# A change to a kernel

A Trainium2 kernel in raw Bass. Each change is traced through the code before it is run; then its result is given, and at the end why.

## The inputs

From the reference program:

~~~python
kernel_name = 'mk_xattn_seq_d1_seqx_r4_0bd340'
~~~

The reference program's inputs, by name, type and shape:

~~~text
x: float32 [8, 112, 256]
ctx_1024: float32 [8, 375, 256]
L0_xattn_W_qkv: float32 [768, 256]
L0_xattn_b_qkv: float32 [768]
L0_xattn_W_o: float32 [256, 256]
L0_xattn_b_o: float32 [256]
L0_xattn_ln_gamma: float32 [256]
L0_xattn_ln_beta: float32 [256]
~~~

## The kernel

This version passes the check below. Parts that the changes do not touch are left out, as marked.

~~~python
from contextlib import ExitStack
import numpy as np
import concourse.bass as bass
from concourse import mybir
F32 = mybir.dt.float32
F32R = mybir.dt.float32r
ACT = mybir.ActivationFunctionType
ALU = mybir.AluOpType
AX_X = mybir.AxisListType.X
B, Q, KV, D, H, DK = 8, 112, 375, 256, 16, 16
EPS = 1e-5
PART = 128
EC = D // PART
NC = 3
KC = KV // NC
KVP = KV + 1
NP = H // 2
NG = H // 4
UNITS = NG * NC
GB = 4
VW = DK + 1
SIDES = 2 * DK
KROW = NP * KVP
Q_STACKS = ((0, 1), (1, 1 + GB), (1 + GB, B))
NQ = len(Q_STACKS)
HP = NP // 2
SPREAD = PART // SIDES
PRODUCTS = ((0, 0), (0, 1), (1, 0))
AHEAD = 3
# ... lines 30 to 39 stand in the diff
EARLY_HEADS = 14
# ... lines 41 to 47 stand in the diff
M1_JOBS = [("K", 0, 1), ("V", 0, 1), ("Q", 1, 1), ("K", 2, 1), ("MT", 0, 1), ("V", 2, 1), ("Q", 2, 1)]
for _i in range(B - AHEAD):
# ... lines 50 to 58 left out
    M0_JOBS.append(("V", _i + AHEAD, 0))
    M1_JOBS.append(("V", _i + AHEAD, 1))
M0_JOBS += [("OT", 4), ("MT", 6), ("OT", 5), ("OT", 6), ("OT_HALF", 0), ("ONT_HALF", 0)]
# ... lines 62 to 68 stand in the diff
    _h = MAX_HEADS[-1].stop if MAX_HEADS else EARLY_HEADS
    _i, _u = divmod(_n, UNITS)
    MAX_HEADS.append(range(_h, min(B * H, _h + (FIRST_HEADS[_i] if _i < len(FIRST_HEADS) else HEADS)[_u])))
assert MAX_HEADS[-1].stop == B * H
def build(nc, x_nat, xT, ctxT, wT, woT, b_cols, bv_cols, b_o, gamma, beta, out):
    ctx = ExitStack()
    with ctx:
        def sb(name, shape, dt=F32):
            return ctx.enter_context(nc.sbuf_tensor(name, shape, dt))
# ... lines 78 to 81 left out
        p_tile = pw[:, :].rearrange("p (r j q) -> p r j q", r=PR, j=4)
        w_hl = [sb(f"w_hl{s}", [PART, EC, 3 * D], F32R) for s in range(2)]
        wo = sb("wo", [PART, EC, D])
        x_space = sb("x_space", [PART, B * D])
        x_raw = x_space[:, 0:EC * B * Q].rearrange("p (e n) -> p e n", e=EC)
        xb = x_space[0:Q, :].rearrange("q (b d) -> q b d", b=B)
        k_stack = [sb(f"k_stack{i}", [PART, NP, KVP], F32R) for i in range(3)]
# ... lines 89 to 102 stand in the diff
        bv = sb("bv", [PART, EC])
        bo_rows = sb("bo_rows", [Q, D])
        g_rows = sb("g_rows", [Q, D])
        be_rows = sb("be_rows", [Q, D])
# ... lines 107 to 116 stand in the diff
        z = [sb(f"z{i}", [Q, D]) for i in range(2)]
        stats = sb("stats", [Q, 6])
        mv = [sb(f"mv{i}", [Q, 2]) for i in range(2)]
        var_eps = sb("var_eps", [Q, 1])
        minus_half = sb("minus_half", [Q, 1])
# ... lines 122 to 126 left out
        mx_bank = [bank(f"mx_bank{i}") for i in range(MR)]
        pv_bank = bank("pv_bank")
# ... lines 129 to 133 left out
        q_in = [[sem(f"q_in{k}_{side}") for side in range(2)] for k in range(NQ)]
        k_in = [[sem(f"k_in{i}_{t}") for t in range(2)] for i in range(3)]
        shift_in = [sem(f"shift_in{i}") for i in range(2)]
        half_in = [sem(f"half_in{t}") for t in range(2)]
        stored = [sem(f"stored{i}") for i in range(2)]
        w_hi, w_lo, wv_lo, x_hi, x_lo = sem("w_hi"), sem("w_lo"), sem("wv_lo"), sem("x_hi"), sem("x_lo")
# ... lines 140 to 143 left out
        q_clear = [sem(f"q_clear{k}") for k in range(NQ)]
        v_ones, bv_ready = sem("v_ones"), sem("bv_ready")
        m_full = [sem(f"m_full{i}") for i in range(len(JOBS))]
        q_hi, q_lo, k_hi, k_lo = sem("q_hi"), sem("q_lo"), sem("k_hi"), sem("k_lo")
        k_taken = sem("k_taken")
        v_ready = sem("v_ready")
        max_full, max_read = sem("max_full"), sem("max_read")
        neg_hi, neg_ready, shift_ready = sem("neg_hi"), sem("neg_ready"), sem("shift_ready")
        st_full, exp_done, pv_done = sem("st_full"), sem("exp_done"), sem("pv_done")
# ... lines 153 to 157 left out
        half_taken, half_norm, half_normT = sem("half_taken"), sem("half_norm"), sem("half_normT")
        last_scaled, last_ready = sem("last_scaled"), sem("last_ready")
        rstd_ready, y_ready, y_scaled, yo_ready = sem("rstd_ready"), sem("y_ready"), sem("y_scaled"), sem("yo_ready")
        W_ORDER = (1, 0, 2)
# ... lines 162 to 173 stand in the diff
        def q_stack_of(b):
            return [b0 <= b < b1 for b0, b1 in Q_STACKS].index(True)
        def m_job(*job):
            m = [job in jobs for jobs in JOBS].index(True)
            return m, JOBS[m].index(job)
# ... lines 179 to 191 left out
        def wait_full(eng, *job):
            m, n = m_job(*job)
            eng.wait_ge(m_full[m], n + 1)
            return m_bank[m]
        def q_pair(a):
            return 2 * (a % HP) + a // HP
        def q_parts(k):
            return q_first if k == 0 else q_hl
        def q_width(k):
# ... lines 201 to 228 stand in the diff
            wsrc = wT.rearrange("(e p) n -> p e n", p=PART)
            xsrc = xT.rearrange("(e p) n -> p e n", p=PART)
            csrc = ctxT.rearrange("(e p) b n -> p e b n", p=PART)
            def load_x(k):
                sp.dma_start(x_raw[:, :, q_rows(k)], xsrc[:, :, q_rows(k)]).then_inc(x_in[k], 16)
            def load_context(b):
                if b >= 2:
                    sp.wait_ge(c_lo, b - 1)
                sp.dma_start(c_raw[b % 2][:, :, 0:KV], csrc[:, :, b, :]).then_inc(c_in[b % 2], 16)
            def load_w(k):
                sp.dma_start(w_raw[:, :, k * D:(k + 1) * D], wsrc[:, :, k * D:(k + 1) * D]).then_inc(w_in[k], 16)
# ... lines 240 to 247 left out
            def stack_k(b, t):
                sp.wait_ge(k_hi, 2 * b + t + 1)
                sp.wait_ge(k_lo, 2 * b + t + 1)
                if b >= 3:
                    sp.wait_ge(st_full, UNITS * (b - 3) + UNITS // 2 * (t + 1))
                else:
                    sp.wait_ge(k_ones[b], 1)
                for slot, part in enumerate((0, 1, 0)):
                    last = SPREAD * (SIDES - 1) + slot
                    sp.dma_start(
                        k_stack[b % 3][slot:last + 1:SPREAD, HP * t:HP * (t + 1), :].rearrange("r a n -> r (a n)")
                        .bitcast(F32),
                        k_hl[b % 2][:, part, t, :].bitcast(F32)).then_inc(k_in[b % 3][t], 16)
            def store(b):
                if b < B - 1:
                    sp.wait_ge(yo_ready, b + 1)
                else:
# ... lines 265 to 278 stand in the diff
                    stack_k(i + AHEAD - 1, 1)
# ... lines 280 to 286 stand in the diff
                    stack_k(i + AHEAD, 0)
            for b in range(3, B):
                store(b)
            for i in range(2):
                sp.wait_ge(stored[i], 16 * (B // 2))
        @block.gpsimd
        def _(pool):
            nc.gpsimd.memset(q_stack[0][:].bitcast(F32), 0.0).then_inc(q_clear[0], 1)
            nc.gpsimd.memset(k_stack[0][:].bitcast(F32), 1.0).then_inc(k_ones[0], 1)
            nc.gpsimd.memset(k_stack[1][:].bitcast(F32), 1.0).then_inc(k_ones[1], 1)
            at = slice(2 * D, 3 * D)
            pool.wait_ge(w_hi, W_ORDER.index(2) + 1)
            nc.gpsimd.tensor_tensor(w_hl[1][:, :, at], w_raw[:, :, at], w_hl[0][:, :, at].bitcast(F32),
                                    op=ALU.subtract).then_inc(wv_lo, 1)
            nc.gpsimd.memset(ident[:, :], 0.0).then_inc(ident_clear, 1)
            pool.wait_ge(ident_clear, 1)
# ... lines 303 to 310 stand in the diff
                                        c_hl[b % 2][:, 0, :, :].bitcast(F32), op=ALU.subtract).then_inc(c_lo, 1)
# ... lines 312 to 322 stand in the diff
                pool.dma_start(tile[:], source.partition_broadcast(Q)).then_inc(const_in, 16)
            pool.wait_ge(x_lo, 3)
# ... lines 325 to 332 stand in the diff
                                        op=ALU.subtract).then_inc(k_lo, 1)
            def bias_into_x():
# ... lines 335 to 348 left out
            def scale_rows(b):
# ... lines 350 to 352 left out
                nc.gpsimd.tensor_scalar(yo[b % 2][:, :], z[b % 2][:, :], mv[b % 2][:, 0:1], rstd[:, 0:1],
                                        op0=ALU.subtract, op1=ALU.mult).then_inc(y_ready, 1)
                pool.wait_ge(y_ready, b + 1)
                nc.gpsimd.tensor_tensor(yo[b % 2][:, :], yo[b % 2][:, :], g_rows[:, :],
                                        op=ALU.mult).then_inc(y_scaled, 1)
                pool.wait_ge(y_scaled, b + 1)
# ... lines 359 to 371 stand in the diff
                    for t in range(2):
                        subtract_k(i + AHEAD, t)
# ... lines 374 to 378 left out
        def _(act):
            wsrc = wT.rearrange("(e p) n -> p e n", p=PART)
            def load_w(k):
                act.dma_start(w_raw[:, :, k * D:(k + 1) * D], wsrc[:, :, k * D:(k + 1) * D]).then_inc(w_in[k], 16)
            load_w(1)
# ... lines 384 to 390 stand in the diff
            def context_hi(b):
                act.wait_ge(c_in[b % 2], 16 * (b // 2 + 1))
# ... lines 393 to 395 left out
                    wait_full(act, "V", b - 2, 1)
                nc.scalar.copy(c_hl[b % 2][:, 0, :, :], c_raw[b % 2][:, :, :]).then_inc(c_hi, 1)
# ... lines 398 to 404 stand in the diff
                                     ACT.Identity,
                                     bias=bqk[:, t:t + 1]).then_inc(q_hi, 1)
            def k_hi_part(b, t):
                src = wait_full(act, "K", b, t)
# ... lines 409 to 412 left out
            def take_k(b, t):
                src = wait_full(act, "K", b, t)
                if b > AHEAD:
                    act.wait_ge(k_lo, 2 * (b - 1) + t + 1)
                nc.scalar.activation(k_full[:, t, :], src[:, 0:KVP], ACT.Identity,
                                     bias=bqk[:, 2 + t:3 + t]).then_inc(k_taken, 1)
            def v_part(b, n):
                src = wait_full(act, "V", b, n)
                if b >= VR:
# ... lines 422 to 430 stand in the diff
            x_hi_part(0)
            w_hi_part(0)
# ... lines 433 to 446 left out
                q_hi_part(1, t)
            v_part(1, 0)
# ... lines 449 to 463 stand in the diff
            context_hi(3)
            for t in range(2):
# ... lines 466 to 468 left out
            def take_o(b):
                act.wait_ge(pv_done, NG * (b + 1))
# ... lines 471 to 473 left out
                nc.scalar.copy(o_raw[b % 2][:, :], pv_bank[:, 0:NG * Q]).then_inc(o_raw_ready, 1)
            def take_half(k):
                b = B - 1
# ... lines 477 to 488 stand in the diff
            def take_o_norm_t(b, *job):
                src = wait_full(act, *job)
                if job[0] == "MT":
                    act.wait_ge(shift_ready, job[1] + 2)
                nc.scalar.copy(o_normT[b % 2][:, :, :],
                               src[:, 0:EC * Q].rearrange("p (k q) -> p k q", k=EC)).then_inc(o_normT_ready, 1)
            for i in range(B):
                for u in range(UNITS):
# ... lines 497 to 503 stand in the diff
                        ACT.Exp, scale=float(DK) ** -0.5).then_inc(exp_done, 1)
                    if u == 1 and i == 0:
                        stack_shift_half(1)
                    if u in (2, 3) and i == 0:
                        v_part(2, u - 2)
                    if u in (4, 5) and i == 0:
# ... lines 510 to 520 stand in the diff
                            take_o_norm_t(NORM_WITH[i + 1], "MT", i + 1)
                    if u == 5 and i == 5:
                        take_o_norm_t(3, "ONT", 3)
                    if u == 8 and i == B - 1:
# ... lines 525 to 533 stand in the diff
        @block.vector
        def _(dve):
            for i in range(2):
# ... lines 537 to 545 stand in the diff
                at = slice(k * D, (k + 1) * D)
                nc.vector.tensor_tensor(w_hl[1][:, :, at], w_raw[:, :, at], w_hl[0][:, :, at].bitcast(F32),
                                        op=ALU.subtract).then_inc(w_lo, 1)
            def context_lo(b):
                dve.wait_ge(c_hi, b + 1)
                nc.vector.tensor_tensor(c_hl[b % 2][:, 1, :, :], c_raw[b % 2][:, :, :],
                                        c_hl[b % 2][:, 0, :, :].bitcast(F32), op=ALU.subtract).then_inc(c_lo, 1)
            def q_lo_part(k, t):
                m, _ = m_job("Q", k, t)
                dve.wait_ge(q_hi, 2 * k + t + 1)
                n = Q_STACKS[k][1] - Q_STACKS[k][0]
                nc.vector.scalar_tensor_tensor(
# ... lines 558 to 560 left out
                    op0=ALU.add, op1=ALU.subtract).then_inc(q_lo, 1)
            def k_lo_part(b, t):
                m, _ = m_job("K", b, t)
                dve.wait_ge(k_hi, 2 * b + t + 1)
                nc.vector.scalar_tensor_tensor(
                    out=k_hl[b % 2][:, 1, t, :], in0=m_bank[m][:, 0:KVP], scalar=bqk[:, 2 + t:3 + t],
                    in1=k_hl[b % 2][:, 0, t, :].bitcast(F32), op0=ALU.add, op1=ALU.subtract).then_inc(k_lo, 1)
            def round_k(b, t):
                dve.wait_ge(k_taken, 2 * (b - AHEAD) + t + 1)
                dve.wait_ge(k_in[(b - 2) % 3][t], 48 * ((b - 2) // 3 + 1))
                nc.vector.tensor_copy(k_hl[b % 2][:, 0, t, :], k_full[:, t, :]).then_inc(k_hi, 1)
            def bias_rows():
                src = wait_full(dve, "BIAS")
                dve.wait_ge(const_in, 48)
                nc.vector.tensor_tensor(bo_rows[:, :], src[0:Q, 0:D], bo_rows[:, :], op=ALU.add).then_inc(bias_ready, 1)
# ... lines 576 to 585 left out
            for i in range(1, VR):
                nc.vector.memset(v_sb[i][:, :, :, DK:VW], 1.0).then_inc(v_ones, 1)
# ... lines 588 to 590 left out
            def head_max(n):
                b, h = n // H, n % H
                dve.wait_ge(max_full, n + 1)
                nc.vector.tensor_reduce(mx[b % 2][:, h % 2, q_pair(h // 2):q_pair(h // 2) + 1], mx_bank[n % MR][0:Q, 0:KV],
                                        axis=AX_X, op=ALU.max, negate=True).then_inc(max_read, 1)
# ... lines 596 to 619 stand in the diff
            def normalise(b):
                src = wait_full(dve, "OT", b)[0:Q, :].rearrange("p (h c) -> p h c", h=H)
                nc.vector.reciprocal(rden[:, :, :], src[:, :, DK:VW]).then_inc(rden_ready, 1)
# ... lines 623 to 626 left out
            def layer_norm(b):
                src = wait_full(dve, "OUT", b)
# ... lines 629 to 631 left out
                nc.vector.tensor_tensor(z[b % 2][:, :], src[0:Q, D:2 * D], xb[:, b, :], op=ALU.add).then_inc(z_ready, 1)
# ... lines 633 to 636 left out
            def take_bv():
                dve.wait_ge(bv_in, 32)
                for e in range(EC):
                    last = nc.vector.tensor_copy(bv_rows[:, e, :], bv[:, e:e + 1].to_broadcast([PART, Q]))
                last.then_inc(bv_ready, 1)
# ... lines 642 to 651 left out
            for i in range(B):
                for u in range(UNITS):
                    heads = MAX_HEADS[UNITS * i + u]
# ... lines 655 to 664 left out
                    if u == X1 and i == 1:
                        bias_rows()
                    if u == X1 and 3 <= i <= 5:
# ... lines 668 to 676 stand in the diff
                        normalise(i - 1)
# ... lines 678 to 685 left out
                    if u == 5 and i == B - 2:
                        nc.vector.memset(mx_bank[2][:, :], 0.0).then_inc(pv_clear, 1)
# ... lines 688 to 691 left out
            def normalise_half(k):
                src = wait_full(dve, "OT_HALF", k)[0:Q, 0:H // 2 * PART // 4].rearrange("p (h c) -> p h c", h=H // 2)
                at = slice(H // 2 * k, H // 2 * (k + 1))
                nc.vector.reciprocal(rden[:, at, :], src[:, :, DK:VW]).then_inc(rden_ready, 1)
# ... lines 696 to 713 left out
            nc.vector.scalar_tensor_tensor(out=yo[b % 2][:, :], in0=last, scalar=mv[b % 2][:, 0:1],
                                           in1=g_rows[:, :], op0=ALU.subtract, op1=ALU.mult).then_inc(last_scaled, 1)
# ... lines 716 to 720 left out
        def _(pe):
# ... lines 722 to 728 left out
            def project(dst, lhs, rhs, hi, rhs_lo, lhs_lo):
                for k, ((a, c), parts) in enumerate(zip(PRODUCTS, (hi, (rhs_lo,), (lhs_lo,)))):
                    for semaphore, count in parts:
                        pe.wait_ge(semaphore, count)
                    for e in range(EC):
                        last = nc.tensor.matmul(dst, lhs(a, e), rhs(c, e), start=(k + e == 0),
                                                stop=(k == len(PRODUCTS) - 1 and e == EC - 1))
                return last
            def w_split(k):
                return W_ORDER.index(k) + 1
# ... lines 739 to 745 stand in the diff
                project(dst[:, 0:KVP], lambda a, e: w_hl[a][:, e, D + t * PART:D + (t + 1) * PART],
                        lambda a, e: c_hl[b % 2][:, a, e, :],
                        ((c_hi, b + 1), (w_hi, w_split(1))), (c_lo, b + 1), (w_lo, w_split(1))).then_inc(full, 1)
            def v_project(b, c):
# ... lines 750 to 752 left out
                last = project(m_bank[m][0:KC, (c % 2) * D:(c % 2 + 1) * D],
# ... lines 754 to 756 left out
                if c != 0:
                    last.then_inc(m_full[m], 1)
            def scores_for_max(n):
                b, h = n // H, n % H
# ... lines 761 to 795 stand in the diff
                    if n >= 2:
                        pe.wait_ge(exp_done, n - 1)
                elif n < WIDE + len(wide_ring):
# ... lines 799 to 834 stand in the diff
                for g in range(NG):
                    last = nc.tensor.transpose(dst[0:Q, g * PART:(g + 1) * PART],
                                               o_raw[b % 2][:, g * Q:(g + 1) * Q], ident[:, :])
                last.then_inc(full, 1)
            def norm_columns(dst, b):
                pe.wait_ge(o_norm_ready, b + 1)
                flat = o_norm[b % 2][:, :, :].rearrange("q h d -> q (h d)")
                for k in range(EC):
                    last = nc.tensor.transpose(dst[:, k * Q:(k + 1) * Q], flat[:, k * PART:(k + 1) * PART],
                                               ident[0:Q, 0:Q])
                return last
            def transpose_o_norm(b):
                dst, full = claim("ONT", b)
                norm_columns(dst, b).then_inc(full, 1)
            def out_project(b):
                dst, full = claim("OUT", b)
                pe.wait_ge(o_normT_ready, b + 1)
                for k in range(EC):
                    last = nc.tensor.matmul(dst[0:Q, D:2 * D], o_normT[b % 2][:, k, :], wo[:, k, :],
                                            start=(k == 0), stop=(k == EC - 1))
# ... lines 855 to 861 stand in the diff
                                               ident[:, :])
                last.then_inc(full, 1)
            def residual():
                dst, _ = claim("OUT", B - 1)
                pe.wait_ge(max_read, B * H)
                pe.wait_ge(xb_ready, B)
                nc.tensor.matmul(dst[0:Q, D:2 * D], ident[0:Q, 0:Q], xb[:, B - 1, :], start=True, stop=False)
            def transpose_norm_half(k):
                dst, full = claim("ONT_HALF", k)
                pe.wait_ge(half_norm, k + 1)
                flat = o_norm[(B - 1) % 2][:, :, :].rearrange("q h d -> q (h d)")
                nc.tensor.transpose(dst[:, 0:Q], flat[:, k * PART:(k + 1) * PART], ident[0:Q, 0:Q]).then_inc(full, 1)
            def out_half(k):
                pe.wait_ge(half_normT, k + 1)
                m, _ = m_job("OUT", B - 1)
                last = nc.tensor.matmul(m_bank[m][0:Q, D:2 * D], o_normT[(B - 1) % 2][:, k, :], wo[:, k, :],
                                        start=False, stop=(k == 1))
                if k == 1:
                    last.then_inc(m_full[m], 1)
            def bias_of_values():
                pe.wait_ge(bv_ready, 1)
                dst, full = claim("BIAS")
                for e in range(EC):
                    last = nc.tensor.matmul(dst[0:Q, 0:D], bv_rows[:, e, :], wo[:, e, :], start=(e == 0),
# ... lines 886 to 900 left out
            for n in range(EARLY_HEADS):
                scores_for_max(n)
                if n in EARLY_JOBS:
# ... lines 904 to 906 left out
                    projects[kind](*at)
            pe.wait_ge(v_ready, 4)
            pe.wait_ge(pv_clear, 1)
            for i in range(B):
# ... lines 911 to 919 stand in the diff
                    if u == X1 and i == 1:
                        bias_of_values()
                    if u == X1 and 3 <= i <= 5:
# ... lines 923 to 939 left out
                    if u == UNITS - 1 and i == B - 1:
# ... lines 941 to 957 stand in the diff
            out_half(1)
def by_stack(a):
    rest = a.shape[1:]
    return a.reshape(2, 4, 2, DK, *rest).transpose(0, 2, 3, 1, *range(4, 4 + len(rest))).reshape(D, *rest)
# ... lines 962 to 987 left out
~~~

## The check

Each version is built for the chip and then run in the instruction-level simulator with its race detector on. The run must end, and the outputs must be finite and agree with the reference within bounds. A version can fail by a data race, a semaphore race, a deadlock, NaN or inf, wrong values, a read of memory that it has not written, or a refusal by the build. The simulator fills memory that was never written with NaN and refuses most reads of bytes that still belong to an earlier tile.

## Change 1, to the kernel above

~~~diff
--- before.py
+++ after.py
@@ -30,10 +30,11 @@
 VR = AHEAD + 1
 PR = 3 * NC
 MR = 3
-X1, X2, U_K = 1, 7, 3
-V_UNITS = ((11, 11, 11), (10, 11, 11), (9, 10, 11))
+Q1_SPLIT = 5
+X1, X2 = 1, 7
+U_K = (3, 5)
+U_V = ((11, 11, 11), (10, 11, 11), (9, 10, 11))
 HALF = UNITS // 2
-V_SLOT = (0, 2, 1)
 NORM_WITH = {3: 0, 4: 1, 5: 2, 6: 4, 7: 5}
 U_MT = (11, 9, X2, X2, X2, X2, 6)
 U_NEGATE = (10, 8, 6, 6, 6, 6, 5)
@@ -41,7 +42,7 @@
 EARLY_JOBS = {1: ("Q", 1, 0), 3: ("Q", 1, 1), 5: ("V", 1, 0), 7: ("V", 1, 1), 9: ("MT", 0, 0), 10: ("V", 1, 2),
               11: ("K", 2, 0), 13: ("K", 2, 1)}
 FIRST_JOBS = {1: (("MT", 0, 1), ("V", 2, 0)), 2: (("V", 2, 1),), 3: (("V", 2, 2),), 4: (("Q", 2, 0),), 5: (("Q", 2, 1),)}
-FIRST_K = 6
+FIRST_K = (6, 8)
 S0_JOBS = [("Q", 0, 0), ("K", 1, 0), ("V", 1, 0), ("MT", 0, 0)]
 S1_JOBS = [("Q", 0, 1), ("K", 1, 1), ("V", 1, 1)]
 M0_JOBS = [("K", 0, 0), ("V", 0, 0), ("Q", 1, 0), ("K", 2, 0), ("V", 2, 0), ("Q", 2, 0)]
@@ -62,7 +63,7 @@
 M1_JOBS += [("OUT", 2), ("ONT", 3), ("OUT", 3), ("OUT", 4), ("MT", 7), ("OUT", 5), ("ONT", 6), ("OUT", 6), ("OT_HALF", 1),
             ("ONT_HALF", 1)]
 JOBS = (M0_JOBS, M1_JOBS, S0_JOBS, S1_JOBS, [("OUT", B - 1)])
-HEADS = (1, 1, 3, 1, 1, 1, 1, 1, 3, 1, 1, 1)
+HEADS = (1, 1, 2, 1, 1, 1, 2, 1, 3, 1, 1, 1)
 FIRST_HEADS = ((2, 1, 2, 2, 2, 2, 2, 2, 2, 1, 1, 1), (2, 2, 2, 2, 2, 1, 2, 1, 2, 2, 2, 2))
 MAX_HEADS = []
 for _n in range(B * UNITS):
@@ -89,14 +90,12 @@
         c_raw = [sb(f"c_raw{i}", [PART, EC, KVP]) for i in range(2)]
         c_hl = [sb(f"c_hl{i}", [PART, 2, EC, KVP], F32R) for i in range(2)]
         k_hl = [sb(f"k_hl{i}", [PART, 2, 2, KVP], F32R) for i in range(2)]
+        k_full = sb("k_full", [PART, 2, KVP])
         q_first = sb("q_first", [PART, 2, 2, 1, Q], F32R)
         q_hl = sb("q_hl", [PART, 2, 2, GB, Q], F32R)
-        q_stack = [sb("q_stack0", [PART, 2, NP, 1, Q], F32R)] + [sb(f"q_stack{k}", [PART, NP, b1 - b0, Q], F32R)
-                                                                 for k, (b0, b1) in enumerate(Q_STACKS) if k > 0]
-        x_hl_last = sb("x_hl_last", [PART, 2, EC, Q_STACKS[2][1] * Q - Q_STACKS[2][0] * Q], F32R)
-        x_hl_early = (q_stack[2][:, :, :, :].rearrange("p a b q -> p (a b q)")[:, 0:2 * EC * Q_STACKS[2][0] * Q]
-                      .rearrange("p (s e n) -> p s e n", s=2, e=EC))
-        k_full = sb("k_full", [PART, 2, KVP])
+        q_stack = [sb(f"q_stack{k}", [PART, 2, NP, b1 - b0, Q], F32R) for k, (b0, b1) in enumerate(Q_STACKS)]
+        x_hl = (q_stack[2][:, :, :, :, :].rearrange("p s a b q -> p (s a b q)")[:, 0:2 * EC * B * Q]
+                .rearrange("p (s e n) -> p s e n", s=2, e=EC))
         v_sb = [sb(f"v_sb{i}", [PART, NC, H, VW]) for i in range(VR)]
         ident = sb("ident", [PART, PART])
         bqk = sb("bqk", [PART, 4])
@@ -107,10 +106,10 @@
         mx = [sb(f"mx{i}", [Q, 2, NP]) for i in range(2)]
         neg_m = [sb(f"neg_m{i}", [Q, 2, 2, NP], F32R) for i in range(2)]
         shift = [sb(f"shift{i}", [2 * 2 * NP, Q], F32R) for i in range(2)]
-        neg_half = [sb(f"neg_half{t}", [Q, 2, 2, HP], F32R) for t in range(2)]
-        shift_half = sb("shift_half", [2 * NP, Q], F32R)
         o_raw = [sb(f"o_raw{i}", [PART, NG * Q]) for i in range(2)]
         bv_rows = o_raw[1][:, 0:EC * Q].rearrange("p (e q) -> p e q", e=EC)
+        neg_half = [sb(f"neg_half{t}", [Q, 2, 2, HP], F32R) for t in range(2)]
+        shift_half = [sb(f"shift_half{t}", [2 * NP, Q], F32R) for t in range(2)]
         rden = sb("rden", [Q, H, 1])
         o_norm = [sb(f"o_norm{i}", [Q, H, DK]) for i in range(2)]
         o_normT = [sb(f"o_normT{i}", [PART, EC, Q]) for i in range(2)]
@@ -162,12 +161,7 @@
         WIDE = UNITS * (B - 2) + HALF
         wide_ring = st_bank + mx_bank[0:1]
         def pv_of(b, g):
-            return mx_bank[2] if b == B - 1 and g == NG // 2 else pv_bank
-        def unit_of(b, half, c, side):
-            return UNITS * b + HALF * half + 2 * c + 1 - side
-        def x_hl(k):
-            return (x_hl_last[:, :, :, :] if k == 2 else
-                    x_hl_early[:, :, :, Q_STACKS[k][0] * Q:Q_STACKS[k][1] * Q])
+            return pv_bank if b < B - 1 or g < NG // 2 else mx_bank[2]
         def st_of(n):
             return st_bank[n % 2] if n < WIDE else wide_ring[(n - WIDE) % len(wide_ring)]
         WARM = 4
@@ -201,28 +195,19 @@
             return (Q_STACKS[k][1] - Q_STACKS[k][0]) * Q
         def q_rows(k):
             return slice(Q_STACKS[k][0] * Q, Q_STACKS[k][1] * Q)
-        def stack_first_q(queue, side):
-            queue.wait_ge(q_hi, 2)
-            queue.wait_ge(q_lo, 2)
-            queue.wait_ge(q_clear[0], 1)
+        def stack_q(queue, k, side):
+            n = Q_STACKS[k][1] - Q_STACKS[k][0]
+            queue.wait_ge(q_hi, 2 * k + 2)
+            queue.wait_ge(q_lo, 2 * k + 2)
+            queue.wait_ge(q_clear[k], 2 if k == 1 else 1)
             for slot, part in enumerate((0, 0, 1)):
                 first = SPREAD * DK * side + slot
-                to = q_stack[0][first:first + SPREAD * (DK - 1) + 1:SPREAD, side, :, :, :]
+                to = q_stack[k][first:first + SPREAD * (DK - 1) + 1:SPREAD, side, :, :, :]
                 at = 64 * side
                 queue.dma_start(
                     to.rearrange("d a b q -> d a (b q)").bitcast(F32),
-                    q_first[at:at + 64, part, :, :, :].rearrange("r t b q -> r t (b q)").bitcast(F32)
-                ).then_inc(q_in[0][side], 16)
-        def stack_q(queue, k):
-            n = Q_STACKS[k][1] - Q_STACKS[k][0]
-            queue.wait_ge(q_hi, 2 * k + 2)
-            queue.wait_ge(q_lo, 2 * k + 2)
-            queue.wait_ge(q_clear[k], 1)
-            for slot, part in enumerate((0, 0, 1)):
-                to = q_stack[k][slot:slot + SPREAD * (SIDES - 1) + 1:SPREAD, :, :, :]
-                queue.dma_start(
-                    to.rearrange("d a b q -> d a (b q)").bitcast(F32),
-                    q_hl[:, part, :, 0:n, :].rearrange("r t b q -> r t (b q)").bitcast(F32)).then_inc(q_in[k][0], 16)
+                    q_parts(k)[at:at + 64, part, :, 0:n, :].rearrange("r t b q -> r t (b q)").bitcast(F32)
+                ).then_inc(q_in[k][side], 16)
         block = ctx.enter_context(nc.Block())
         @block.sync
         def _(sp):
@@ -265,14 +250,15 @@
                     sp.wait_ge(last_ready, 1)
                 sp.dma_start(out[b], yo[b % 2][:, :]).then_inc(stored[b % 2], 16)
             stack_k(0, 0)
-            stack_first_q(sp, 0)
+            stack_q(sp, 0, 0)
             stack_k(0, 1)
             load_context(3)
             for t in range(2):
                 stack_k(1, t)
-            stack_q(sp, 1)
-            stack_k(2, 0)
-            stack_k(2, 1)
+            for side in range(2):
+                stack_q(sp, 1, side)
+            for t in range(2):
+                stack_k(2, t)
             load_context(4)
             for i in range(B):
                 if i >= 1 and i + AHEAD - 1 < B:
@@ -280,7 +266,8 @@
                 if i + AHEAD + 2 < B:
                     load_context(i + AHEAD + 2)
                 if i == 1:
-                    stack_q(sp, 2)
+                    for side in range(2):
+                        stack_q(sp, 2, side)
                 if 3 <= i <= 5:
                     store(i - 3)
                 if i + AHEAD < B:
@@ -303,8 +290,9 @@
             nc.gpsimd.affine_select(out=ident[:, :], in_=ident[:, :], compare_op=ALU.not_equal, fill=1.0,
                                     base=0, pattern=[[-1, PART]], channel_multiplier=1).then_inc(ident_ready, 1)
             nc.gpsimd.memset(minus_half[:, :], -0.5).then_inc(half_ready, 1)
-            stack_first_q(pool, 1)
-            nc.gpsimd.memset(q_stack[1][:, :, :, :].bitcast(F32), 0.0).then_inc(q_clear[1], 1)
+            stack_q(pool, 0, 1)
+            nc.gpsimd.memset(q_stack[1][:, 0, Q1_SPLIT:NP, :, :].bitcast(F32), 0.0)
+            nc.gpsimd.memset(q_stack[1][:, 1, :, :, :].bitcast(F32), 0.0).then_inc(q_clear[1], 1)
             def context_lo(b):
                 pool.wait_ge(c_hi, b + 1)
                 nc.gpsimd.tensor_tensor(c_hl[b % 2][:, 1, :, :], c_raw[b % 2][:, :, :],
@@ -312,11 +300,12 @@
             pool.wait_ge(c_lo, 2)
             context_lo(2)
             nc.gpsimd.memset(k_stack[2][:].bitcast(F32), 1.0).then_inc(k_ones[2], 1)
-            context_lo(3)
             pool.wait_ge(x_lo, 2)
             pool.wait_ge(x_hi, 3)
-            nc.gpsimd.tensor_tensor(x_hl(2)[:, 1, :, :], x_raw[:, :, q_rows(2)], x_hl(2)[:, 0, :, :].bitcast(F32),
+            at = q_rows(2)
+            nc.gpsimd.tensor_tensor(x_hl[:, 1, :, at], x_raw[:, :, at], x_hl[:, 0, :, at].bitcast(F32),
                                     op=ALU.subtract).then_inc(x_lo, 1)
+            context_lo(3)
             for tile, source in ((bv, bv_cols), (wo, woT.rearrange("(e p) n -> p e n", p=PART))):
                 pool.dma_start(tile[:], source).then_inc(bv_in, 16)
             for tile, source in ((bo_rows, b_o), (g_rows, gamma), (be_rows, beta)):
@@ -325,8 +314,11 @@
             pool.dma_start(xb[:, :, :], x_nat.rearrange("b q d -> q b d")).then_inc(xb_in, 16)
             def clear_q():
                 for t in range(2):
-                    wait_full(pool, "Q", 1, t)
-                nc.gpsimd.memset(q_stack[2][:, :, :, :].bitcast(F32), 0.0).then_inc(q_clear[2], 1)
+                    wait_full(pool, "Q", 2, t)
+                for side in range(2):
+                    for a in range(NP):
+                        last = nc.gpsimd.memset(q_stack[2][:, side, a, :, :].bitcast(F32), 0.0)
+                last.then_inc(q_clear[2], 1)
             def subtract_k(b, t):
                 pool.wait_ge(k_hi, 2 * b + t + 1)
                 nc.gpsimd.tensor_tensor(k_hl[b % 2][:, 1, t, :], k_full[:, t, :], k_hl[b % 2][:, 0, t, :].bitcast(F32),
@@ -359,13 +351,13 @@
                 nc.gpsimd.tensor_tensor(yo[b % 2][:, :], yo[b % 2][:, :], be_rows[:, :],
                                         op=ALU.add).then_inc(yo_ready, 1)
             for i in range(B):
-                if i == 0:
-                    clear_q()
                 if 3 <= i <= 5:
                     inverse_deviation(i - 3)
                     scale_rows(i - 3)
                 if i + AHEAD + 1 < B:
                     context_lo(i + AHEAD + 1)
+                if i == 0:
+                    clear_q()
                 if i == 1:
                     bias_into_x()
                 if i + AHEAD < B:
@@ -384,7 +376,7 @@
             act.dma_start(bqk[:, :], b_cols).then_inc(bqk_in, 16)
             def x_hi_part(k):
                 act.wait_ge(x_in[k], 16)
-                nc.scalar.copy(x_hl(k)[:, 0, :, :], x_raw[:, :, q_rows(k)]).then_inc(x_hi, 1)
+                nc.scalar.copy(x_hl[:, 0, :, q_rows(k)], x_raw[:, :, q_rows(k)]).then_inc(x_hi, 1)
             def w_hi_part(k):
                 act.wait_ge(w_in[k], 16)
                 nc.scalar.copy(w_hl[0][:, :, k * D:(k + 1) * D], w_raw[:, :, k * D:(k + 1) * D]).then_inc(w_hi, 1)
@@ -398,7 +390,8 @@
             def q_hi_part(k, t):
                 src = wait_full(act, "Q", k, t)
                 if k == 2:
-                    act.wait_ge(q_in[1][0], 48)
+                    for side in range(2):
+                        act.wait_ge(q_in[1][side], 48)
                 n = Q_STACKS[k][1] - Q_STACKS[k][0]
                 nc.scalar.activation(q_parts(k)[:, 0, t, 0:n, :],
                                      src[:, 0:q_width(k)].rearrange("p (b q) -> p b q", b=n),
@@ -422,9 +415,9 @@
                     act.wait_ge(pv_done, NG * (b - VR + 1))
                 else:
                     act.wait_ge(v_ones, b + 1)
-                chunks = NC - 1 if n == 0 else 1
-                to = v_sb[b % VR][0:KC, n:NC:2, :, 0:DK]
-                nc.scalar.copy(to, src[0:KC, 0:chunks * D].rearrange("p (c h d) -> p c h d", c=chunks, h=H)
+                c0, chunks = (0, 2) if n == 0 else (2, 1)
+                nc.scalar.copy(v_sb[b % VR][0:KC, c0:c0 + chunks, :, 0:DK],
+                               src[0:KC, 0:chunks * D].rearrange("p (c h d) -> p c h d", c=chunks, h=H)
                                ).then_inc(v_ready, 1)
             context_hi(0)
             w_hi_part(1)
@@ -449,15 +442,15 @@
             x_hi_part(2)
             def stack_shift_half(t):
                 act.wait_ge(shift_ready, t + 1)
-                rows = (shift[0], shift_half)[t]
-                for side in range(2):
-                    first = 2 * DK * SPREAD // 2 * side + SPREAD - 1
-                    act.dma_start(q_stack[0][first:first + SIDES + 1:SIDES, side, t:NP:2, 0, :].bitcast(F32),
-                                  rows[NP * side:NP * (side + 1), :].bitcast(F32)).then_inc(half_in[t], 16)
+                for part in range(2):
+                    at = SPREAD * part + SPREAD - 1
+                    act.dma_start(q_stack[0][at:at + 1, :, t:NP:2, 0, :].rearrange("l s a q -> (l s) a q").bitcast(F32),
+                                  shift_half[t][NP * part:NP * (part + 1), :].bitcast(F32)).then_inc(half_in[t], 16)
             def stack_shift(b):
                 k = q_stack_of(b)
                 act.wait_ge(shift_ready, b + 2)
-                act.dma_start(q_stack[k][SPREAD - 1:SPREAD + 3 * SIDES:SIDES, :, b - Q_STACKS[k][0], :].bitcast(F32),
+                act.dma_start(q_stack[k][SPREAD - 1:2 * SPREAD:SPREAD, :, :, b - Q_STACKS[k][0], :]
+                              .rearrange("l s a q -> l (s a) q").bitcast(F32),
                               shift[b % 2][:, :].bitcast(F32)).then_inc(shift_in[b % 2], 16)
             stack_shift_half(0)
             v_part(1, 1)
@@ -477,12 +470,8 @@
                 act.wait_ge(pv_done, NG * b + NG // 2 * (k + 1))
                 if k == 0:
                     wait_full(act, "OT", b - 2)
-                    at = slice(0, NG // 2 * Q)
-                    nc.scalar.copy(o_raw[b % 2][:, at], pv_bank[:, at]).then_inc(half_taken, 1)
-                else:
-                    for g in range(NG // 2, NG):
-                        at = slice(g * Q, (g + 1) * Q)
-                        nc.scalar.copy(o_raw[b % 2][:, at], pv_of(b, g)[:, at]).then_inc(half_taken, 1)
+                at = slice(NG // 2 * Q * k, NG // 2 * Q * (k + 1))
+                nc.scalar.copy(o_raw[b % 2][:, at], pv_of(b, NG // 2 * k)[:, at]).then_inc(half_taken, 1)
             def take_half_t(k):
                 src = wait_full(act, "ONT_HALF", k)
                 nc.scalar.copy(o_normT[(B - 1) % 2][:, k, :], src[:, 0:Q]).then_inc(half_normT, 1)
@@ -497,7 +486,7 @@
                     n = UNITS * i + u
                     act.wait_ge(st_full, n + 1)
                     if n >= PR:
-                        act.wait_ge(pv_done, NG // 2 * ((n - PR) // HALF + 1))
+                        act.wait_ge(pv_done, (n - PR) // NC + 1)
                     nc.scalar.activation(
                         p_tile[0:KC, n % PR, :, :],
                         st_of(n)[0:KC, 0:4 * Q].rearrange("p (j q) -> p j q", j=4),
@@ -510,11 +499,10 @@
                         q_hi_part(2, u - 4)
                     if u == (X1 if i < B - 1 else X1 + 2) and i >= 1:
                         take_o(i - 1)
-                    if u == (FIRST_K if i == 0 else X1 + 1) and i + AHEAD + 1 < B:
+                    if u == (6 if i == 0 else X1 + 1) and i + AHEAD + 1 < B:
                         context_hi(i + AHEAD + 1)
-                    if u == (FIRST_K if i == 0 else U_K) + 2 and i + AHEAD < B:
-                        for t in range(2):
-                            take_k(i + AHEAD, t)
+                    if u in (FIRST_K if i == 0 else U_K) and i + AHEAD < B:
+                        take_k(i + AHEAD, (FIRST_K if i == 0 else U_K).index(u))
                     if i + 1 < B and u == min(U_MT[i] + 1, UNITS - 1):
                         stack_shift(i + 1)
                         if i + 1 in NORM_WITH:
@@ -525,9 +513,10 @@
                         take_o_norm_t(B - 2, "ONT", B - 2)
                     if u == 9 and i == B - 1:
                         take_half(0)
-                    if u == UNITS - 1 and i + AHEAD < B:
+                    if i + AHEAD < B:
                         for n in range(2):
-                            v_part(i + AHEAD, n)
+                            if u == U_V[min(i, 2)][n + 1]:
+                                v_part(i + AHEAD, n)
             take_half_t(0)
             take_half(1)
             take_half_t(1)
@@ -537,9 +526,11 @@
                 nc.vector.memset(c_raw[i][:, :, KV:KVP], 0.0).then_inc(c_pad, 1)
             nc.vector.memset(v_sb[0][:, :, :, :], 1.0).then_inc(v_ones, 1)
             nc.vector.memset(pv_bank[:, :], 0.0).then_inc(pv_clear, 1)
+            nc.vector.memset(q_stack[1][:, 0, 0:Q1_SPLIT, :, :].bitcast(F32), 0.0).then_inc(q_clear[1], 1)
             def x_lo_part(k):
                 dve.wait_ge(x_hi, k + 1)
-                nc.vector.tensor_tensor(x_hl(k)[:, 1, :, :], x_raw[:, :, q_rows(k)], x_hl(k)[:, 0, :, :].bitcast(F32),
+                at = q_rows(k)
+                nc.vector.tensor_tensor(x_hl[:, 1, :, at], x_raw[:, :, at], x_hl[:, 0, :, at].bitcast(F32),
                                         op=ALU.subtract).then_inc(x_lo, 1)
             def w_lo_part(k):
                 dve.wait_ge(w_hi, W_ORDER.index(k) + 1)
@@ -596,24 +587,22 @@
             def negate_half(t):
                 dve.wait_ge(max_read, H // 2 * (t + 1))
                 src = mx[0][:, :, t:NP:2]
-                hi = neg_half[t][:, :, 0, :]
+                hi = neg_half[t][:, 0, :, :]
                 nc.vector.tensor_tensor(hi, src, src, op=ALU.max).then_inc(neg_hi, 1)
                 dve.wait_ge(neg_hi, t + 1)
-                nc.vector.tensor_tensor(neg_half[t][:, :, 1, :], src, hi.bitcast(F32), op=ALU.subtract).then_inc(neg_ready, 1)
+                nc.vector.tensor_tensor(neg_half[t][:, 1, :, :], src, hi.bitcast(F32), op=ALU.subtract).then_inc(neg_ready, 1)
             def negate(b):
                 dve.wait_ge(max_read, H * (b + 1))
-                hi = neg_m[b % 2][:, :, 0, :]
+                hi = neg_m[b % 2][:, 0, :, :]
                 nc.vector.tensor_tensor(hi, mx[b % 2][:, :, :], mx[b % 2][:, :, :], op=ALU.max).then_inc(neg_hi, 1)
                 dve.wait_ge(neg_hi, b + 2)
-                nc.vector.tensor_tensor(neg_m[b % 2][:, :, 1, :], mx[b % 2][:, :, :], hi.bitcast(F32),
+                nc.vector.tensor_tensor(neg_m[b % 2][:, 1, :, :], mx[b % 2][:, :, :], hi.bitcast(F32),
                                         op=ALU.subtract).then_inc(neg_ready, 1)
             def take_shift_half(t):
                 src = wait_full(dve, "MT", 0, t)
-                nc.vector.tensor_copy((shift[0][0:2 * NP, :], shift_half[:, :])[t], src[0:2 * NP, 0:Q]).then_inc(shift_ready, 1)
+                nc.vector.tensor_copy(shift_half[t][:, :], src[0:2 * NP, 0:Q]).then_inc(shift_ready, 1)
             def take_shift(b):
                 src = wait_full(dve, "MT", b)
-                if b == 2:
-                    dve.wait_ge(half_in[0], 32)
                 if b >= 3:
                     dve.wait_ge(shift_in[b % 2], 16 * ((b - 1) // 2))
                 nc.vector.tensor_copy(shift[b % 2][:, :], src[0:2 * 2 * NP, D:D + Q]).then_inc(shift_ready, 1)
@@ -668,9 +657,8 @@
                         layer_norm(i - 3)
                     if i + 1 < B and u == U_NEGATE[i]:
                         negate(i + 1)
-                    if u == (FIRST_K if i == 0 else U_K) + 3 and i + AHEAD < B:
-                        for t in range(2):
-                            round_k(i + AHEAD, t)
+                    if u - 1 in (FIRST_K if i == 0 else U_K) and i + AHEAD < B:
+                        round_k(i + AHEAD, (FIRST_K if i == 0 else U_K).index(u - 1))
                     if i + 1 < B and u == U_MT[i]:
                         take_shift(i + 1)
                     if u == X2 and 1 <= i <= 4:
@@ -739,7 +727,7 @@
             def q_project(k, t):
                 dst, full = claim("Q", k, t)
                 project(dst[:, 0:q_width(k)], lambda a, e: w_hl[a][:, e, t * PART:(t + 1) * PART],
-                        lambda a, e: x_hl(k)[:, a, e, :],
+                        lambda a, e: x_hl[:, a, e, q_rows(k)],
                         ((x_hi, k + 1), (w_hi, w_split(0))), (x_lo, k + 1), (w_lo, w_split(0))).then_inc(full, 1)
             def k_project(b, t):
                 dst, full = claim("K", b, t)
@@ -761,35 +749,31 @@
                 if h % (H // 2) == 0:
                     pe.wait_ge(k_in[b % 3][h // (H // 2)], 48 * (b // 3 + 1))
                 k = q_stack_of(b)
-                if b == 0 and h < 2:
-                    pe.wait_ge(q_in[0][h], 48)
-                if b >= 1 and b == Q_STACKS[k][0] and h == 0:
-                    pe.wait_ge(q_in[k][0], 48)
+                if h < 2 and b == Q_STACKS[k][0]:
+                    pe.wait_ge(q_in[k][h], 48)
                 if n >= MR:
                     pe.wait_ge(max_read, n - MR + 1)
                 side = h % 2
-                rows = slice(64 * side, 64 * side + 64) if b >= 1 else slice(0, PART)
-                q = (q_stack[0][rows, side, q_pair(h // 2), 0, :] if b == 0 else
-                     q_stack[k][rows, q_pair(h // 2), b - Q_STACKS[k][0], :])
-                nc.tensor.matmul(mx_bank[n % MR][0:Q, 0:KVP], q, k_stack[b % 3][rows, h // 2, :],
-                                 start=True, stop=True).then_inc(max_full, 1)
+                nc.tensor.matmul(mx_bank[n % MR][0:Q, 0:KVP],
+                                 q_stack[k][:, side, q_pair(h // 2), b - Q_STACKS[k][0], :],
+                                 k_stack[b % 3][:, h // 2, :], start=True, stop=True).then_inc(max_full, 1)
             def transpose_max_half(t):
                 dst, full = claim("MT", 0, t)
                 pe.wait_ge(neg_ready, t + 1)
-                nc.tensor.transpose(dst[0:2 * NP, 0:Q], neg_half[t][:, :, :, :].rearrange("q s l a -> q (s l a)").bitcast(F32),
+                nc.tensor.transpose(dst[0:2 * NP, 0:Q], neg_half[t][:, :, :, :].rearrange("q l s a -> q (l s a)").bitcast(F32),
                                     ident[0:Q, 0:Q]).then_inc(full, 1)
             def transpose_max(b):
                 dst, full = claim("MT", b)
                 pe.wait_ge(neg_ready, b + 2)
                 if b in NORM_WITH:
                     norm_columns(dst, NORM_WITH[b])
-                nc.tensor.transpose(dst[0:2 * 2 * NP, D:D + Q], neg_m[b % 2][:, :, :, :].rearrange("q s l a -> q (s l a)").bitcast(F32),
+                nc.tensor.transpose(dst[0:2 * 2 * NP, D:D + Q], neg_m[b % 2][:, :, :, :].rearrange("q l s a -> q (l s a)").bitcast(F32),
                                     ident[0:Q, 0:Q]).then_inc(full, 1)
-            def shifted_scores(i, u, heads):
-                n, half, c, side = UNITS * i + u, u // HALF, u % HALF // 2, 1 - u % 2
+            def shifted_scores(i, u):
+                n, g, c = UNITS * i + u, u // NC, u % NC
                 qk = q_stack_of(i)
                 if i == 0 and u % HALF == 0:
-                    pe.wait_ge(half_in[half], 32)
+                    pe.wait_ge(half_in[u // HALF], 32)
                 if i >= 1 and u == 0:
                     pe.wait_ge(shift_in[i % 2], 16 * ((i + 1) // 2))
                 if n < WIDE + 2:
@@ -799,36 +783,27 @@
                     pe.wait_ge(max_read, B * H)
                 else:
                     pe.wait_ge(exp_done, n - len(wide_ring) + 1)
-                rows = slice(64 * side, 64 * side + 64)
-                for p in range(HP):
-                    a = HP * half + p
-                    q = (q_stack[0][rows, side, q_pair(a), 0, :] if i == 0 else
-                         q_stack[qk][rows, q_pair(a), i - Q_STACKS[qk][0], :])
-                    last = nc.tensor.matmul(st_of(n)[0:KC, p * Q:(p + 1) * Q],
-                                            k_stack[i % 3][rows, a, c * KC:(c + 1) * KC], q, start=True, stop=True)
-                    if p == 0:
-                        for h in heads:
-                            scores_for_max(h)
+                for k in range(2):
+                    last = nc.tensor.matmul(st_of(n)[0:KC, k * 2 * Q:(k + 1) * 2 * Q],
+                                            k_stack[i % 3][:, 2 * g + k, c * KC:(c + 1) * KC],
+                                            q_stack[qk][:, :, q_pair(2 * g + k), i - Q_STACKS[qk][0], :], start=True, stop=True)
                 last.then_inc(st_full, 1)
-            def values(b, half, chunks=range(NC)):
-                pe.wait_ge(exp_done, unit_of(b, half, chunks[-1], 0) + 1)
-                if half == 0 and chunks[0] == 0:
+            def values(b, g, chunks=range(NC)):
+                pe.wait_ge(exp_done, UNITS * b + NC * g + chunks[-1] + 1)
+                if g == 0 and chunks[0] == 0:
                     pe.wait_ge(v_ready, 2 * b + 2)
                     if b >= 1:
                         pe.wait_ge(o_raw_ready, b)
-                if b == B - 1 and half == 1 and chunks[0] == 0:
+                if b == B - 1 and g == NG // 2:
                     pe.wait_ge(pv_clear, 2)
-                for g in (2 * half, 2 * half + 1):
-                    if b == B - 1 and g == NG - 1 and chunks[0] == 0:
-                        pe.wait_ge(half_taken, 1)
-                    for c in chunks:
-                        for j in range(4):
-                            last = nc.tensor.matmul(pv_of(b, g)[32 * j:32 * j + VW, g * Q:(g + 1) * Q],
-                                                    v_sb[b % VR][0:KC, V_SLOT[c], 4 * g + j, :],
-                                                    p_tile[0:KC, unit_of(b, half, c, j % 2) % PR, 2 * (g % 2) + j // 2, :],
-                                                    start=(c == 0), stop=(c == NC - 1))
-                    if chunks[-1] == NC - 1:
-                        last.then_inc(pv_done, 1)
+                for c in chunks:
+                    for j in range(4):
+                        last = nc.tensor.matmul(pv_of(b, g)[32 * j:32 * j + VW, g * Q:(g + 1) * Q],
+                                                v_sb[b % VR][0:KC, c, 4 * g + j, :],
+                                                p_tile[0:KC, (UNITS * b + NC * g + c) % PR, j, :],
+                                                start=(c == 0), stop=(c == NC - 1))
+                if chunks[-1] == NC - 1:
+                    last.then_inc(pv_done, 1)
             def transpose_o(b):
                 dst, full = claim("OT", b)
                 pe.wait_ge(o_raw_ready, b + 1)
@@ -855,7 +830,7 @@
                 last.then_inc(full, 1)
             def transpose_half(k):
                 dst, full = claim("OT_HALF", k)
-                pe.wait_ge(half_taken, 2 * k + 1)
+                pe.wait_ge(half_taken, k + 1)
                 for g in range(2):
                     at = (NG // 2 * k + g) * Q
                     last = nc.tensor.transpose(dst[0:Q, g * PART:(g + 1) * PART], o_raw[(B - 1) % 2][:, at:at + Q],
@@ -911,9 +886,14 @@
                 for u in range(UNITS):
                     n = UNITS * i + u
                     heads = MAX_HEADS[n]
-                    shifted_scores(i, u, heads[:1])
-                    if u % HALF == 1 + (n > WIDE) and n > 2:
-                        values(*divmod(n // HALF - 1, 2))
+                    shifted_scores(i, u)
+                    for h in heads[:1]:
+                        scores_for_max(h)
+                    if i == B - 1 and u in (5, 8, 11):
+                        values(i, u // NC - 1)
+                    elif u % HALF == 1 + (n > WIDE) and n > 2 and not (i == B - 1 and u > 2):
+                        for group in (n // NC - 2, n // NC - 1):
+                            values(*divmod(group, NG))
                     if i == 0:
                         for kind, *at in FIRST_JOBS.get(u, ()):
                             projects[kind](*at)
@@ -941,17 +921,17 @@
                         transpose_half(0)
                         residual()
                     if i + AHEAD < B:
-                        first = FIRST_K if i == 0 else U_K
-                        if u in range(first, first + 2):
-                            k_project(i + AHEAD, u - first)
+                        for t in range(2):
+                            if u == (FIRST_K if i == 0 else U_K)[t]:
+                                k_project(i + AHEAD, t)
                         for c in range(NC):
-                            if u == V_UNITS[min(i, 2)][c]:
+                            if u == U_V[min(i, 2)][c]:
                                 v_project(i + AHEAD, c)
                     for h in heads[1:]:
                         scores_for_max(h)
             transpose_norm_half(0)
-            values(B - 1, 1, range(NC - 1))
-            values(B - 1, 1, range(NC - 1, NC))
+            values(B - 1, NG - 1, range(NC - 1))
+            values(B - 1, NG - 1, range(NC - 1, NC))
             out_half(0)
             transpose_half(1)
             transpose_norm_half(1)
~~~

### Trace

1. Hunks in order:
- Constants: `U_K = (3, 5)`, `U_V`, `Q1_SPLIT = 5`, `FIRST_K = (6, 8)`; `V_SLOT` goes.
- `HEADS` moves one head from unit 2 to unit 6.
- SBUF: `q_stack[1]` and `q_stack[2]` gain a side dimension; `x_hl` becomes one view of `q_stack[2]`; `x_hl_last` goes; `shift_half` becomes two tiles.
- `pv_of` is rewritten; `unit_of` goes.
- `stack_q` takes a side and increments `q_in[k][side]`.
- Pool: split clear of `q_stack[1]`, later `context_lo(3)`, `clear_q` waits on `("Q", 2, t)`.
- Activation: `v_part` slots, shift rows 3 and 7, the `p_tile` wait, `take_k` per half, `v_part` at two units, `take_half` as one copy.
- Vector: clears part of `q_stack[1]`, (l s a) order in `neg_m` and `neg_half`, `round_k` per half.
- PE: 128-row scores with both sides in one matmul, values per group of 3 units, new K units.

2. Space. `q_stack[1]` is 2·8·4·112·4 = 28672 B (was 14336), `q_stack[2]` is 21504 B (was 10752), `x_hl_last` frees 5376 B and `shift_half` adds 448 B, so growth is 20160 B. Sum: `pw` 16128 if it holds just `p_tile`, `w_hl` 12288, `wo` 2048, `x_space` 8192, `k_stack` 36096, `c_raw` 6016, `c_hl` 12032, `k_hl` 12032, `k_full` 3008, `q_first` 1792, `q_hl` 7168, `q_stack` 57344, `v_sb` 13056, `o_raw` 3584, and about 14 KB of small tiles. That is about 204.8 KB in decimal against about 212,800 B. With a separate 6144 B `w_raw` it is still about 210.9 KB. It fits on the printed shapes; the lines declaring `pw` are left out.

3. View bounds. `x_hl` takes 2·2·8·112 = 3584 elements of the 5376 in `q_stack[2]`. Its last readers are the three Q projections. `clear_q` waits on `("Q", 2, 0)` and `("Q", 2, 1)`, and PE matmuls complete in program order per the Trainium skill's TensorE page, so the clear follows every projection. This closes.

4. Do the zero rows make the 128-row product right? Side 0 data occupies rows 0..63 and side 1 rows 64..127 of its own side slice; the rest was cleared. `q_clear[1]` reaches 2 (Vector for pairs 0..4 of side 0, Pool for the rest), and `stack_q` waits for 2. The two Pool memsets both lie before the wait, but only the second increments. The first has no increment of its own, and the GPSIMD page says cores proceed independently on consecutive Pool instructions. Each core handles its own 16 partitions of both instructions in turn, and completion of the second needs all eight cores; how the race detector credits the first is not printed. No fault is shown.

5. Shift rows. `neg_m` is [q, l, s, a], so its transpose gives 32 rows in (l s a) order. `q_stack[k][3:8:4, :, :, b, :]` names rows 3 and 7, in the order l, s, a. `k_stack` rows 3 and 7 are never overwritten, since slots are 0, 1, 2 modulo 4, and hold 1.0. Values agree. The half form merges a one-partition dimension with the side dimension, "(l s) a q"; whether the builder keeps the partition step there is not visible, so a small build risk stays open.

6. `p_tile` reuse. Unit n overwrites slot n % 9, last used by unit n−9, of group (n−9)//3; `act.wait_ge(pv_done, (n - PR) // NC + 1)` covers it. For n = 9 it needs `pv_done` 1. At n = 7, `u % HALF == 1` runs groups 0 and 1, after a wait on `exp_done` 6. Unit 9 then proceeds. This closes.

7. K schedule. For i = 0, PE issues `k_project(3, 0)` at u = 6 and `k_project(3, 1)` at u = 8. Activation takes them at the same units, and Vector rounds at 7 and 9. `take_k` waits only on a job issued after scores of the same unit. Whether moving half 1 from unit 4 to 5 crosses another claim on its bank depends on left-out job lines.

8. The `HEADS` hunk. New sum: 1+1+2+1+1+1+2+1+3+1+1+1 = 16, equal to the old one. Does every `negate` still come after its last `head_max`? `EARLY_HEADS` is 14; the `FIRST_HEADS` rows sum to 20 and 22. So heads reach 34 after i = 0, 56 after i = 1, then 72, 88, 104 and 120 after i = 2, 3, 4 and 5.

9. Middle trip, i = 2. Starting at 56, the stops after units 0..6 are 57, 58, 60, 61, 62, 63, 65. `negate(3)` is at `U_NEGATE[2]` = 6 and waits for `max_read` 64. Head 63 is the first of unit 6, so that works if the unit's heads precede `negate`. The body of that section is left out. The same pattern holds for i = 3, 4, 5, whose entries are also 6.

10. Last trip, i = 6. Starting at 120, the stops are 121 (u0), 122 (u1), 124 (u2), 125 (u3), 126 (u4), 127 (u5), 128 (u6, capped). `U_NEGATE = (10, 8, 6, 6, 6, 6, 5)` is untouched, so `U_NEGATE[6]` is 5. At i = 6, u = 5, Vector meets `if i + 1 < B and u == U_NEGATE[i]: negate(i + 1)`, whose first line is `dve.wait_ge(max_read, H * (b + 1))` with b = 7, that is 128.

11. Who can raise `max_read` to 128? Only `head_max` increments it, on Vector. The printed `heads = MAX_HEADS[UNITS * i + u]` assigns head 127 to unit 78, which is i = 6, u = 6. Vector has issued heads 0..126, so the count stands at 127. The missing increment lies later on the same queue, behind the wait. With the old `HEADS` the stops at i = 6 were 121, 122, 125, 126, 127, 128, so head 127 fell in u5 and the wait was met. The moved head removes exactly that one.

12. Could another engine release it? PE can issue `scores_for_max(127)` at unit 78, but this raises `max_full`, not `max_read`. PE later waits for `transpose_max(7)`'s `neg_ready`, and Activation for PE's `st_full`, so all stall behind Vector. The left-out Vector lines would have to read a later unit's heads early to avoid this; the printed assignment gives no sign of it.

13. Weighing. Step 10's self-wait holds on every schedule and is independent of timing. The half-shift rearrange and the K claim order are only possible faults. The forecast is a hang, with Vector waiting for `max_read` 128 at 127.

Verdict before the run: it deadlocks (chance of passing: 5 in 100).

### Result

The version was refused by the build.

~~~text
AssertionError: Cannot rearrange SBTensorHandle or PSumTensorHandle across different partitions
  line 966, in kernel: build(nc, *args, out)
  line 370, in build: @block.scalar
  line 455, in _: stack_shift_half(0)
  line 447, in stack_shift_half: act.dma_start(q_stack[0][at:at + 1, :, t:NP:2, 0, :].rearrange("l s a q -> (l s) a q").bitcast(F32),
~~~

## Trying a fix

Step 5 left this refusal open: line 447 merges the partition `l` into `(l s)`. A repair needs a merge confined to free dimensions. Steps 10 and 11 find a second fault: `negate(7)` precedes head 127, so its entry in `U_NEGATE` must move to 6.

~~~diff
--- before.py
+++ after.py
@@ -38,5 +38,5 @@
 NORM_WITH = {3: 0, 4: 1, 5: 2, 6: 4, 7: 5}
 U_MT = (11, 9, X2, X2, X2, X2, 6)
-U_NEGATE = (10, 8, 6, 6, 6, 6, 5)
+U_NEGATE = (10, 8, 6, 6, 6, 6, 6)
 EARLY_HEADS = 14
 EARLY_JOBS = {1: ("Q", 1, 0), 3: ("Q", 1, 1), 5: ("V", 1, 0), 7: ("V", 1, 1), 9: ("MT", 0, 0), 10: ("V", 1, 2),
@@ -445,5 +445,5 @@
                 for part in range(2):
                     at = SPREAD * part + SPREAD - 1
-                    act.dma_start(q_stack[0][at:at + 1, :, t:NP:2, 0, :].rearrange("l s a q -> (l s) a q").bitcast(F32),
+                    act.dma_start(q_stack[0][at:at + 1, :, t:NP:2, 0, :].rearrange("l s a q -> l (s a) q").bitcast(F32),
                                   shift_half[t][NP * part:NP * (part + 1), :].bitcast(F32)).then_inc(half_in[t], 16)
             def stack_shift(b):
~~~

The step of `s` is 8·Q, four steps of 2·Q in `a`, so `(s a)` is one even run of eight rows, in the source's order. At unit 6 head 127 is the first head, issued before `negate(7)`, and `take_shift(7)` follows it. The left-out `transpose_max` call likely stands after `heads[:1]`. Bank claims for the later K half, and the unincremented first Pool memset, remain the risks. Passing is likelier than not. Chance of passing: 66 in 100.

The patched version passed the check.

The run confirms that the patched version builds and passes the check; it was not run on a chip. The patch cures the refusal and gives up nothing of the merged transfer. "A repair needs a merge" is too strong: a slice per side needs none. "Must move to 6" is too: a head moved earlier would do. No run tested the `U_NEGATE` hunk alone, and the place of the `transpose_max` call is a guess.

## Why change 1 failed

In raw Bass a `rearrange` of an SBUF or PSUM operand may merge free dimensions that make one even run but may not group the partition axis with a free dimension. The message reports this, and the slice `at:at + 1` at line 447 shows that length 1 is no exception. The changed `stack_shift` keeps its partition axis alone. Before the change this place indexed `side` and had no `rearrange`, which protected it.

The second rule is that a queue may not wait for a count that only its own later instructions raise. Before the change `HEADS` put the last head in unit 5, ahead of `negate(7)`.

On a chip. The build refuses this version, so no program exists and nothing reaches a chip.

The trace in hindsight. Step 5 had the right line. It wrote that the form "merges a one-partition dimension with the side dimension", but left it as "a small build risk", and step 13 called it "only possible". `stack_shift` in the same hunk and the earlier `stack_first_q` leave axis 0 alone, and that contrast deserved more weight. Step 13 also ranked a hang above it, although a build refusal comes before any run.

Steps 8 to 11 recount correctly. The deadlock they find is likely, since it rests on left-out Vector lines, and it was not run in the refused version. The patched version moves `negate(7)` behind the last head, so its passing does not show whether the unpatched order would have hung.

Step 7 said `take_k` "waits only on a job"; for `b > AHEAD` it also waits on `k_lo`.

To carry over. When a change rewrites an SBUF or PSUM operand with `rearrange`, check that the partition axis is not grouped with a free axis, even when its slice has length 1. Rank a build refusal of this kind before any fault that needs a run.
